# A change to a kernel

A Trainium2 kernel in raw Bass. Each change is traced through the code before it is run; then its result is given, and at the end why.

## The kernel

This version passes the check below. Parts that the changes do not touch are left out, as marked.

~~~python
import math
from contextlib import ExitStack
import concourse.bass as bass
from concourse import mybir
ALU = mybir.AluOpType
ACT = mybir.ActivationFunctionType
AX = mybir.AxisListType
F32 = mybir.dt.float32
BF16 = mybir.dt.bfloat16
I32 = mybir.dt.int32
U32 = mybir.dt.uint32
P = 128
HEADS, HD = 16, 8
# ... lines 14 to 16 left out
PARTS = 3
# ... lines 18 to 23 left out
def decoder_layer(nc, t, out):
    B, S, D = t["x"].shape
    KEYS = t["ctx_1024"].shape[1]
    EXPERTS, _, FF3 = t["expert_w"].shape
    FF = FF3 // 3
    SF = t["shared_gateT"].shape[1]
    CH = SF // P
    TOK = B * S
    JP = 4
    NG = B // JP
    GT = JP * S
# ... lines 35 to 38 left out
    RING = 8
    TILES = TOK // P + EXPERTS
    SLOTS = TILES * P
    ROW = D + 4
    assert S == D == P and FF == P and HEADS * HD == D and GT == 512
    SCORE_SCALE = float(D) ** -0.5
    UNITS = ((0, 6), (6, 11), (11, 16))
    with ExitStack() as ctx:
        def sb(name, shape, dt=F32):
            return ctx.enter_context(nc.sbuf_tensor(name, shape, dt))
        def arena(name, size):
            start = nc.sbuf_base
            ctx.enter_context(nc.sbuf_tensor(name, [P, size // 4], F32))
            def phase():
                at = [start]
                def place(n, shape, dt=F32):
                    tile = nc.alloc_sbuf_tensor_at(n, shape, dt, offset=at[0])
# ... lines 56 to 58 left out
                    at[0] += -(-words * mybir.dt.size(dt) // 32) * 32
                    assert at[0] <= start + size, (n, at[0] - start)
# ... lines 61 to 63 left out
        def sem(name):
            return ctx.enter_context(nc.semaphore(name))
        bank = [ctx.enter_context(nc.psum_tensor(f"bank{i}", [P, 512], F32)) for i in range(8)]
# ... lines 67 to 69 left out
        routed = nc.dram_tensor("routed", (TOK + SLOTS, D), F32).ap()
        ident = sb("ident_s", [P, P])
# ... lines 72 to 76 left out
        before = sb("before_b", [P, P], BF16)
        ones_b = sb("ones_b", [P, P], BF16)
        expert_no = sb("expert_no", [P, EXPERTS])
        tile_no = sb("tile_no", [P, TILES])
        token_no = sb("token_no", [P, B], I32)
        slot_no = sb("slot_no_s", [P, TILES], I32)
# ... lines 83 to 88 left out
        map_w = sb("map_w", [P, 2, P])
        map_b = sb("map_b", [P, 2])
        fcw = sb("fcw", [P, 2, D])
        fcb = sb("fcb", [P, D])
        rw = sb("rw", [P, EXPERTS])
        sg = sb("sg", [P, SF])
        su = sb("su", [P, SF])
# ... lines 96 to 102 stand in the diff
        vals = sb("vals", [KEYS, B, HEADS, EX + 1])
        stats3 = sb("stats3", [P, B, 6])
        mv = sb("mv", [P, B, 2])
        std = sb("std", [P, B])
# ... lines 107 to 113 stand in the diff
                  "qres", "qmid", "qlo", "ctxTp", "ctxT", "zkp", "kf", "khi", "kres", "kmid", "klo", "vp", "v_ready",
                  "ap", "amax", "neg", "mhi", "mres", "mmid", "mlo", "mTp", "mT", "bp", "expd", "avp", "avs",
                  "ones_rows", "set", "v_cur", "tavp", "rden", "avn", "t2p", "t2", "fcp", "x2", "stat3", "mean3",
                  "xb2", "std3", "xn3", "h_kept", "hTp", "hT", "lgp", "lgT", "lgtp", "lg", "r_step", "oh", "rankp",
                  "escore", "sc_ready", "pos", "rows", "scat", "etile", "gup", "silu", "act", "downp", "x3", "tTp",
                  "tT", "tgup", "tsilu", "tact", "tyd", "ty", "res_add", "res_out"):
            s[n] = sem(n)
        x_in = [sem(f"x_in{i}") for i in range(2)]
        c_in = [sem(f"c_in{i}") for i in range(2)]
        parts_in = [sem(f"parts_in{i}") for i in range(NBUF)]
        m_in = [sem(f"m_in{i}") for i in range(NBUF)]
        q_sent = [[sem(f"q_sent{par}_{hf}") for hf in range(2)] for par in range(2)]
# ... lines 126 to 132 stand in the diff
            return isinstance(g, int) and g == 0
        def wait_on_copy(v, semaphore, value):
            v.wait_ge(semaphore, value)
            v.tensor_copy(carrier[:], eps[:])
        CONSTS = [(ident, "ident"), (headmask, "headmask"), (signs, "signs"), (signcol, "signcol"),
                  (before_f, "before"), (expert_no, "expert_no"), (tile_no, "tile_no"), (token_no, "token_no"), (slot_no, "slot_no"),
                  (map_w, "fm_wT"), (map_b[:, 0:1], "fm_b"), (m_col, "m_col"),
# ... lines 140 to 143 left out
        LATE = [(fcw, "fc_wT"), (rw, "router_wT"), (sg, "shared_gateT"), (su, "shared_upT"), (sd, "shared_downT")]
        def ap_of(a):
            return a if isinstance(a, bass.AP) else a[:]
        def sp_phase0(sp):
            sp.dma_start(xs[:, 0:JP], x_seq(0)).then_inc(x_in[0], 16)
            for dst, name in CONSTS:
                sp.dma_start(ap_of(dst), t[name]).then_inc(s["const_in"], 16)
            for dst, name in ROWS_BCAST:
                sp.dma_start(dst, t[name].rearrange("(o f) -> o f", o=1).broadcast_to([P, D])).then_inc(s["const_in"], 16)
        N_CONST = 16 * (len(CONSTS) + len(ROWS_BCAST))
        def dve_phase0(v):
# ... lines 155 to 157 left out
            v.wait_ge(s["const_in"], N_CONST)
            v.tensor_copy(ident_b[:], ident[:]).then_inc(s["cast"], 1)
            v.tensor_copy(before[:], before_f[:]).then_inc(s["cast"], 1)
            v.tensor_tensor(map_w[:], map_w[:], signs[:], ALU.mult).then_inc(s["map_ready"], 1)
            v.tensor_tensor(map_b[:, 1:2], map_b[:, 0:1], signcol[:], ALU.mult).then_inc(s["map_ready"], 1)
            v.wait_ge(s["esc"], 1)
            v.tensor_scalar(inv_scale[:, 1:2], inv_scale[:, 0:1], 1.0, None, ALU.add).then_inc(s["esc_dve"], 1)
            v.wait_ge(s["esc_dve"], 1)
            v.reciprocal(inv_scale[:, 2:3], inv_scale[:, 1:2]).then_inc(s["esc_dve"], 1)
        def act_phase0(a):
            a.wait_ge(s["const_in"], N_CONST)
            a.activation(inv_scale[:, 0:1], m_col[:], ACT.Exp, scale=-1.0).then_inc(s["esc"], 1)
            a.wait_ge(s["esc_dve"], 2)
# ... lines 171 to 182 left out
        xnT = [sb1(f"xnT{i}", [P, GT]) for i in range(2)]
# ... lines 184 to 187 left out
        qT = sb1("qT", [P, GT])
        mt = sb1("mt", [P, GT])
        mw = sb1("mw", [P, GT])
        xn2 = [sb1(f"xn2_{i}", [P, JP, D]) for i in range(2)]
        def sp_phase1(sp):
            sp.dma_start(seqs(xs, 1), x_seq(1)).then_inc(x_in[1], 16)
            with sp.Fori(1, NG // 2) as g2:
                for par in range(2):
                    sp.wait_ge(x_in[par], g2 * 16)
                    sp.dma_start(seqs(xs, g2 * 2 + par), x_seq(g2 * 2 + par)).then_inc(x_in[par], 16)
        def loop1(eng, step):
            def group(g2, k):
                if isinstance(g2, int):
                    g = g2 * 2 + k
                    return (g, g % 2, g // 2) if 0 <= g < NG else None
                return (g2 * 2 + k, k % 2, g2 + k // 2)
            def at(g2, k):
                step(group(g2, k + 3), group(g2, k + 2), group(g2, k + 1), group(g2, k))
            for i in range(-3, 0):
                at(0, i)
            with eng.Fori(0, NG // 2 - 2) as g2:
                at(g2, 0)
                at(g2, 1)
            for i in range(NG - 4, NG):
                at(0, i)
        def x_of(g, j):
            return xs[:, bass.ds(g * JP + j, 1)].rearrange("p o f -> p (o f)")
        def dve_phase1(v):
# ... lines 216 to 223 left out
            def scale_and_bias(g, k, std_s, rstd_s, bias_s):
# ... lines 225 to 227 left out
                v.scalar_tensor_tensor(out=ln_bias[k][:], in0=ln_mv[k][:, :, 0], scalar=-1.0, in1=ln_rstd[k][:],
                                       op0=ALU.mult, op1=ALU.mult).then_inc(s[bias_s], 1)
            def step(first, front, middle, back):
                if first:
                    g, par, g2 = first
                    v.wait_ge(x_in[par], g2 * 16 + 16)
                    statistics(g, 0, "stat1", "mean1")
                if middle:
                    g, par, _ = middle
                    v.wait_ge(s["sq1"], g + 1)
                    v.tensor_reduce(ss[:], sq[:].rearrange("p j (h d) -> p (j h) d", d=HD), AX.X, ALU.add).then_inc(s["ss1"], 1)
# ... lines 239 to 245 left out
                if back:
# ... lines 247 to 249 left out
                    x_g = seqs(xs, g).rearrange("p j f -> p (j f)")
                    v.tensor_tensor(x_g, bank[7][:], x_g, ALU.add).then_inc(s["x1"], 1)
# ... lines 252 to 254 left out
                if front:
                    g, par, _ = front
                    for j in range(JP):
                        v.wait_ge(s["qkvp"], g * JP + (j + 1))
                        v.tensor_tensor(qkv[par][:, j], bank[1 + j][:, 0:3 * D], bqkv[:], ALU.add).then_inc(s["qkv1"], 1)
                if middle:
                    g, par, _ = middle
                    v.wait_ge(s["kvp"], g + 1)
                    v.scalar_tensor_tensor(out=mt[:].rearrange("p (j f) -> p j f", j=JP),
                                           in0=bank[6][:].rearrange("p (j f) -> p j f", j=JP), scalar=inv_scale[:, 3:4],
                                           in1=headmask[:].rearrange("p (o f) -> p o f", o=1).broadcast_to([P, JP, P]),
                                           op0=ALU.mult, op1=ALU.mult).then_inc(s["mt1"], 1)
            v.wait_ge(s["inv_ready"], 1)
            loop1(v, step)
        def act_phase1(a):
# ... lines 270 to 277 left out
            def step(first, front, middle, back):
                if front:
                    g, par, _ = front
                    a.wait_ge(s["xT1p"], g + 1)
                    a.copy(xnT[par][:], bank[0][:]).then_inc(s["xT1"], 1)
# ... lines 283 to 298 left out
                if middle:
                    g = middle[0]
                    a.wait_ge(s["qTp"], g + 1)
                    a.copy(qT[:], bank[5][:]).then_inc(s["qT1"], 1)
                if back:
                    g = back[0]
                    a.wait_ge(s["xT2p"], g + 1)
                    a.copy(xT[:, bass.ds(g * GT, GT)], bank[7][:]).then_inc(s["xT2"], 1)
                if middle:
                    g = middle[0]
                    a.wait_ge(s["mwp"], g + 1)
                    a.copy(mw[:], bank[6][:]).then_inc(s["mw1"], 1)
            a.wait_ge(s["set"], 1)
            loop1(a, step)
        def pool_phase1(p):
            def step(first, front, middle, back):
                if middle:
                    g, par, _ = middle
                    p.wait_ge(s["rn1"], g + 1)
                    for j in range(JP):
                        qk = qkv[par][:, j, 0:2 * D].rearrange("p (h d) -> p h d", d=HD)
                        r = rn[:, j * 2 * HEADS:(j + 1) * 2 * HEADS].rearrange("p (h o) -> p h o", o=1).broadcast_to([P, 2 * HEADS, HD])
                        p.tensor_tensor(qk, qk, r, ALU.mult).then_inc(s["qkn1"], 1)
                if first:
                    g = first[0]
                    p.wait_ge(s["xn1"], g + 1)
                    p.tensor_tensor(seqs(xs, g), seqs(xs, g),
                                    bo[:].rearrange("p (o f) -> p o f", o=1).broadcast_to([P, JP, D]), ALU.add).then_inc(s["xb1"], 1)
            p.wait_ge(s["const_in"], N_CONST)
            loop1(p, step)
        def pe_phase1(pe):
            def step(first, front, middle, back):
# ... lines 331 to 338 left out
                if front:
                    g, par, _ = front
                    pe.wait_ge(s["xn1"], g + 1)
                    for j in range(JP):
                        i = pe.transpose(bank[0][:, j * P:(j + 1) * P], xn[par][:, j], ident[:])
                    i.then_inc(s["xT1p"], 1)
                    pe.wait_ge(s["xT1"], g + 1)
                    if not is_first(g):
# ... lines 347 to 350 left out
                if middle:
                    g, par, _ = middle
                    for j in range(JP):
                        pe.wait_ge(s["qkn1"], g * JP + (j + 1))
                        i = pe.transpose(bank[5][:, j * P:(j + 1) * P], qkv[par][:, j, 0:D], ident[:])
# ... lines 356 to 360 left out
                if back:
                    g, par, _ = back
                    pe.wait_ge(s["xn2"], g + 1)
                    for j in range(JP):
                        i = pe.transpose(bank[7][:, j * P:(j + 1) * P], xn2[par][:, j], ident[:])
# ... lines 366 to 372 left out
            pe.wait_ge(s["const_in"], N_CONST)
# ... lines 374 to 376 left out
        qf = [[qkv[par][:].rearrange("p j f -> p (j f)")[:, hf * GT:(hf + 1) * GT] for hf in range(2)] for par in range(2)]
        kf = [[sb2(f"kf{par}_{hf}", [P, JK])[:] for hf in range(2)] for par in range(2)]
        qpart = [[sb2(f"qpart{par}_{hf}", [P, PARTS, GT], BF16) for hf in range(2)] for par in range(2)]
        kpart = [[sb2(f"kpart{par}_{hf}", [P, PARTS, JK], BF16) for hf in range(2)] for par in range(2)]
        res_q = [sb2(f"res_q{hf}", [P, GT]) for hf in range(2)]
        res_k = [sb2(f"res_k{hf}", [P, JK]) for hf in range(2)]
        def loop2(eng, body):
            for par in range(2):
                body(par, par, 0)
            with eng.Fori(1, NG // 2) as g2:
                for par in range(2):
                    body(g2 * 2 + par, par, g2)
        def sp_phase2(sp, prefetch):
# ... lines 390 to 393 left out
            def body(g, par, g2):
                for hf in range(2):
                    heads = slice(hf * HALF, (hf + 1) * HALF)
                    sp.wait_ge(s["klo"], g * 2 + (hf + 1))
                    for a in range(PARTS):
                        sp.dma_start(kparts[a, :, heads, bass.ds(g * JK, JK)].rearrange("e h t -> h e t"),
                                     kpart[par][hf][:, a]).then_inc(k_sent[par][hf], 16)
                for hf in range(2):
                    heads = slice(hf * HALF, (hf + 1) * HALF)
                    sp.wait_ge(s["qlo"], g * 2 + (hf + 1))
                    sp.dma_start(qparts[heads, :, :, bass.ds(g * GT, GT)].rearrange("h e a t -> (h e) a t"),
                                 qpart[par][hf][:]).then_inc(q_sent[par][hf], 16)
            with sp.Fori(0, NG // 2 - 1) as g2:
                for par in range(2):
                    sp.wait_ge(s["ctxTp"], g2 * 2 + (par + 1))
# ... lines 409 to 419 left out
        def pe_phase2(pe):
            def body(g, par, g2):
                first = is_first(g)
                pe.wait_ge(c_in[par], g2 * 16 + 16)
                for j in range(JP):
                    i = pe.transpose(bank[0][:, j * KEYS:(j + 1) * KEYS], ctx_s[par][:, j], ident[0:KEYS, 0:KEYS])
                i.then_inc(s["ctxTp"], 1)
                pe.wait_ge(s["ctxT"], g + 1)
                if not first:
                    pe.wait_ge(s["khi"], g * 2)
                for hf in range(2):
                    pe.matmul(bank[1 + hf][:, 0:JK], map_w[:, hf], ctxT[:], start=True, stop=True).then_inc(s["zkp"], 1)
                if not first:
                    pe.wait_ge(s["qhi"], g * 2)
                for hf in range(2):
                    pe.matmul(bank[3 + hf][:], map_w[:, hf], xT[:, bass.ds(g * GT, GT)],
                              start=True, stop=True).then_inc(s["zqp"], 1)
                pe.wait_ge(s["kf"], g * 2 + 2)
                if not first:
                    pe.wait_ge(s["v_ready"], g * 2)
                for hf in range(2):
                    for j in range(JP):
                        i = pe.transpose(bank[5 + j // 2][0:KEYS, (j % 2) * 2 * P + hf * P:(j % 2) * 2 * P + (hf + 1) * P],
                                         kf[par][hf][:, j * KEYS:(j + 1) * KEYS], ident[:])
                i.then_inc(s["vp"], 1)
            pe.wait_ge(s["xT2"], NG)
            loop2(pe, body)
        def act_phase2(a):
            def features(g, par, g2, hf, z, f, part, zp, f_done, hi_done, lo, sent, loads):
# ... lines 449 to 452 left out
                if not (isinstance(g, int) and g < 2):
                    a.wait_ge(sent, g2 * (16 * loads))
                a.activation(part[:, 0], z, ACT.Exp, bias=map_b[:, 1:2]).then_inc(s[hi_done], 1)
            def body(g, par, g2):
                a.wait_ge(s["ctxTp"], g + 1)
                a.copy(ctxT[:], bank[0][:, 0:JK]).then_inc(s["ctxT"], 1)
                for hf in range(2):
                    features(g, par, g2, hf, bank[1 + hf][:, 0:JK], kf[par][hf], kpart[par][hf],
                             "zkp", "kf", "khi", "klo", k_sent[par][hf], PARTS)
                for hf in range(2):
                    features(g, par, g2, hf, bank[3 + hf][:], qf[par][hf], qpart[par][hf],
                             "zqp", "qf", "qhi", "qlo", q_sent[par][hf], 1)
                a.wait_ge(s["vp"], g + 1)
                for jj in range(2):
                    a.copy(vals[:, bass.ds(g * JP + 2 * jj, 2), :, 0:EX],
                           bank[5 + jj][0:KEYS].rearrange("p (j h e) -> p j h e", j=2, e=EX)).then_inc(s["v_ready"], 1)
            a.wait_ge(s["map_ready"], 2)
            loop2(a, body)
        def dve_phase2(v):
            def body(g, par, g2):
                if not is_first(g):
                    v.wait_ge(s["qlo"], g * 2)
                for hf in range(2):
                    v.wait_ge(s["qhi"], g * 2 + (hf + 1))
                    v.tensor_tensor(res_q[hf][:], qf[par][hf], qpart[par][hf][:, 0], ALU.subtract).then_inc(s["qres"], 1)
                for hf in range(2):
                    v.wait_ge(s["qres"], g * 2 + (hf + 1))
                    v.tensor_copy(qpart[par][hf][:, 1], res_q[hf][:]).then_inc(s["qmid"], 1)
                for hf in range(2):
                    v.wait_ge(s["qmid"], g * 2 + (hf + 1))
                    v.tensor_tensor(qpart[par][hf][:, 2], res_q[hf][:], qpart[par][hf][:, 1], ALU.subtract).then_inc(s["qlo"], 1)
            loop2(v, body)
        def pool_phase2(p):
            def body(g, par, g2):
                if not is_first(g):
                    p.wait_ge(s["klo"], g * 2)
                for hf in range(2):
                    p.wait_ge(s["khi"], g * 2 + (hf + 1))
                    p.tensor_tensor(res_k[hf][:], kf[par][hf], kpart[par][hf][:, 0], ALU.subtract).then_inc(s["kres"], 1)
                for hf in range(2):
                    p.wait_ge(s["kres"], g * 2 + (hf + 1))
                    p.tensor_tensor(kpart[par][hf][:, 1], res_k[hf][:], eps_p[:].broadcast_to([P, JK]), ALU.add).then_inc(s["kmid"], 1)
                for hf in range(2):
                    p.wait_ge(s["kmid"], g * 2 + (hf + 1))
                    p.tensor_tensor(kpart[par][hf][:, 2], res_k[hf][:], kpart[par][hf][:, 1], ALU.subtract).then_inc(s["klo"], 1)
            p.wait_ge(s["filled"], 16)
# ... lines 499 to 519 left out
        def loop3(eng, body, step_a):
# ... lines 521 to 523 left out
            with eng.Fori(0, NA // NBUF - 1) as g4:
# ... lines 525 to 528 left out
        def is_last(g, n=0):
            return isinstance(g, int) and g >= NA - n
        def load_parts(sp, g, r):
            for at, part, n in Q_RUNS:
                for i in range(n):
                    sp.dma_start(qst[r][(at + i) * EX:(at + i + 1) * EX],
                                 qparts[:, :, part, bass.ds(g * JA * S, JA * S)].rearrange("h e t -> e h t")).then_inc(parts_in[r], 16)
            for at, part, n in K_RUNS:
                sp.dma_start(kst[r][at * EX:(at + n) * EX],
                             kparts[part:part + n, :, :, bass.ds(g * JA * KEYS, JA * KEYS)].rearrange("a e h t -> (a e) h t")).then_inc(parts_in[r], 16)
        def sp_phase3(sp):
            def shift(g, r):
                sp.wait_ge(s["mT"], g + 1)
                for j in range(JA):
                    at = j * (PARTS + 1) * HEADS
                    sp.dma_start(qst[r][ROWS:SHIFT_ROWS, :, j * S:(j + 1) * S], mT[r % 2][at:at + PARTS * HEADS]).then_inc(m_in[r], 16)
            def step_a(g, r, gb):
                if g == 0:
                    shift(g, r)
                    load_parts(sp, 2, 2)
                    all_sent(sp, NG // 2)
            def body(g, r, gb):
                if not is_last(g, 3):
                    if not (is_first(g)):
                        sp.wait_ge(s["bp"], g * (4 * JA))
                    load_parts(sp, g + 3, (r + 3) % NBUF)
                if not is_last(g, 1):
                    shift(g + 1, (r + 1) % NBUF)
            loop3(sp, body, step_a)
        def pe_phase3(pe):
            def scores(g, r, j, u):
                h0, h1 = UNITS[u]
                n = j * len(UNITS) + u
                if not (is_first(g) and n < 2):
# ... lines 563 to 568 left out
            def turn_shift(g):
                if not is_first(g):
# ... lines 571 to 581 left out
            def attend(g, r, j, tails, ahead):
                for u in range(5):
                    if u < 4:
                        n = j * 4 + u
                        if not (is_first(g) and n < 2):
# ... lines 587 to 596 left out
                    if u > 0:
# ... lines 598 to 601 left out
                        if u == 1 and not (is_first(g) and j == 0):
# ... lines 603 to 614 left out
            def tail(g, j):
                def t1():
                    pe.wait_ge(s["avs"], g * JA + (j + 1))
                    for u in range(4):
                        i = pe.transpose(bank[6][:, u * P:(u + 1) * P], avs[:, u * P:(u + 1) * P], ident[:])
                    i.then_inc(s["tavp"], 1)
                def t2():
                    pe.wait_ge(s["avn"], g * JA + (j + 1))
                    for k in range(2):
                        i = pe.transpose(bank[7][:, k * P:(k + 1) * P], avn[:, k * HALF:(k + 1) * HALF].rearrange("p h e -> p (h e)"), ident[:])
# ... lines 625 to 631 left out
            def body(g, r, gb):
                pe.wait_ge(m_in[r], gb * (16 * JA) + 16 * JA)
                first = is_first(g)
                more = not is_last(g, 2)
                rn_, gn = (r + 2) % NBUF, (gb if r < 2 else gb + 1)
                def ahead(j):
                    def f(u):
                        if j == 0 and u == 0 and more:
                            pe.wait_ge(parts_in[rn_], gn * LOADS + LOADS)
                        if j == 0 and u == 3 and not is_last(g, 1):
                            turn_shift(g + 1)
                        if more and u < len(UNITS):
                            scores(g + 2, rn_, j, u)
                    return f
                attend(g, r, 0, [] if first else tail(g - 1, 1), ahead(0))
                attend(g, r, 1, tail(g, 0), ahead(1))
            pe.wait_ge(s["ones_rows"], 1 + NBUF)
            pe.wait_ge(s["weights_in"], 16 * len(LATE))
            pe.wait_ge(s["v_ready"], 2 * NG)
# ... lines 651 to 653 left out
        def dve_phase3(v):
# ... lines 655 to 663 left out
            def parts(g):
                v.wait_ge(s["amax"], g * (3 * JA) + 3 * JA)
                v.tensor_scalar(mx[:], mx[:], -1.0, None, ALU.mult).then_inc(s["neg"], 1)
# ... lines 667 to 674 left out
            def tail(g, j, stage):
                b = g * JA + j
                if stage == 1:
# ... lines 678 to 681 left out
                    v.tensor_tensor(avn[:], av[:, :, 0:EX], rden[:].rearrange("p (h o) -> p h o", o=1).broadcast_to([P, HEADS, EX]),
                                    ALU.mult).then_inc(s["avn"], 1)
                if stage == 2:
                    if is_first(g) and j == 0:
                        v.wait_ge(s["xb2"], 1)
                    v.wait_ge(s["fcp"], b + 1)
                    x_b = xs[:, bass.ds(b, 1)].rearrange("p o f -> p (o f)")
                    v.tensor_tensor(x_b, bank[5][:, 0:D], x_b, ALU.add).then_inc(s["x2"], 1)
                    wait_on_copy(v, s["x2"], b + 1)
                    v.bn_stats(stats3[:, bass.ds(b, 1)].rearrange("p o f -> p (o f)"), x_b).then_inc(s["stat3"], 1)
            def body(g, r, gb):
                first = is_first(g)
                more = not is_last(g, 2)
                for j in range(JA):
                    back = None if (first and j == 0) else ((g - 1, 1) if j == 0 else (g, 0))
                    if more:
                        maxima(g + 2, j * 3)
                        maxima(g + 2, j * 3 + 1)
                    if back:
                        tail(*back, 1)
                    if more:
                        maxima(g + 2, j * 3 + 2)
                    v.wait_ge(s["avp"], g * (4 * JA) + (4 * j + 4))
                    v.tensor_copy(avs[:], bank[4][:]).then_inc(s["avs"], 1)
                    if back:
                        tail(*back, 2)
                if more:
                    parts(g + 2)
# ... lines 710 to 713 left out
        def act_phase3(a):
            def copy_shift(g, r):
                a.wait_ge(s["mTp"], g + 1)
                a.copy(mT[r % 2][:], bank[5][:, 256:256 + S // 2].bitcast(BF16)).then_inc(s["mT"], 1)
# ... lines 718 to 720 left out
            def body(g, r, gb):
                first = is_first(g)
                for j in range(JA):
                    back = None if (first and j == 0) else (g * JA + j - 1)
                    for u in range(4):
                        n = j * 4 + u
                        a.wait_ge(s["bp"], g * (4 * JA) + (n + 1))
                        if not (first and n < 2):
                            a.wait_ge(s["avp"], g * (4 * JA) + (n - 1))
                        a.activation(prob[u % 2][:].rearrange("p c t -> p (c t)"), bank[2 + u % 2][0:KEYS], ACT.Exp,
                                     scale=SCORE_SCALE).then_inc(s["expd"], 1)
                        if j == 0 and u == 2 and not is_last(g, 1):
                            copy_shift(g + 1, (r + 1) % NBUF)
                        if u == 3 and back is not None:
                            a.wait_ge(s["t2p"], back + 1)
                            a.copy(avnT[:], bank[7][:, 0:2 * P]).then_inc(s["t2"], 1)
            loop3(a, body, step_a)
            a.wait_ge(s["t2p"], B)
            a.copy(avnT[:], bank[7][:, 0:2 * P]).then_inc(s["t2"], 1)
        def pool_phase3(p):
            p.wait_ge(s["v_ready"], 2 * NG)
# ... lines 742 to 745 left out
            p.wait_ge(s["xn2"], NG)
            p.tensor_tensor(xs[:], xs[:], fcb[:].rearrange("p (o f) -> p o f", o=1).broadcast_to([P, B, D]),
                            ALU.add).then_inc(s["xb2"], 1)
            with p.Fori(1, B // (2 * JA)) as i:
# ... lines 750 to 752 left out
        sb4 = late()
        N_LG = B * EXPERTS
        h_rows = sb4("h_rows", [P, B, ROW])
        lgT = [sb4(f"lgT{i}", [EXPERTS, GT]) for i in range(2)]
        lg = sb4("lg_s", [P, N_LG])
        best = sb4("best", [P, B])
        wrk = sb4("wrk", [P, N_LG])
        low = sb4("low", [P, B])
        oh = sb4("oh_s", [P, N_LG])
        oh_b = sb4("oh_b", [P, N_LG], BF16)
        tot = sb4("tot", [P, N_LG])
        cum = sb4("cum", [P, N_LG])
        onesf = sb4("onesf", [P, N_LG])
        cnt = sb4("cnt", [P, EXPERTS])
        cnt_i = sb4("cnt_i", [P, EXPERTS], I32)
        tiles_f = sb4("tiles_f", [P, EXPERTS])
        tile_end = sb4("tile_end", [P, EXPERTS])
        adj = sb4("adj", [P, EXPERTS])
        esc = sb4("esc_s", [P, B])
        score = sb4("score_s", [P, B])
        posf = sb4("posf", [P, B])
        pos = sb4("pos_s", [P, B], I32)
        owner_w = sb4("owner_w", [P, TILES, EXPERTS])
        owner_f = sb4("owner_f", [P, TILES])
        owner = sb4("owner", [P, TILES], I32)
        s_g = [sb4(f"s_g{i}", [P, GT]) for i in range(2)]
        act = [sb4(f"act{i}", [P, GT]) for i in range(CH)]
        sb5 = early()
        t_row = [sb5(f"t_row{i}", [P, ROW]) for i in range(RING)]
        t_w = [sb5(f"t_w{i}", [P, FF3]) for i in range(RING)]
        t_hT = [sb5(f"t_hT{i}", [P, P]) for i in range(2)]
        t_sg = [sb5(f"t_sg{i}", [P, P]) for i in range(2)]
# ... lines 785 to 791 stand in the diff
            return ap.rearrange("p (o m) -> p o m", o=1).broadcast_to([P, n, ap.shape[1]])
        def dve_phase4(v):
            def step(i):
                steps[0] += 1
                i.then_inc(s["r_step"], 1)
                v.wait_ge(s["r_step"], steps[0])
            steps = [0]
            def gated(g, c):
                v.wait_ge(s["silu"], g * CH + (c + 1))
                v.tensor_tensor(act[c][:], bank[BK_UP[c % 2]][:], s_g[c % 2][:], ALU.mult).then_inc(s["act"], 1)
            def add_down(g, par):
                v.wait_ge(s["downp"], g + 1)
                x_g = seqs(xs, g).rearrange("p j f -> p (j f)")
                v.tensor_tensor(x_g, bank[BK_DOWN[par]][:], x_g, ALU.add).then_inc(s["x3"], 1)
# ... lines 806 to 811 left out
            for g in range(NG):
# ... lines 813 to 815 left out
                for j in range(JP):
                    b = g * JP + j
                    i = v.tensor_scalar(xn[g % 2][:, j], xs[:, b], mv[:, b, 0:1], rstd[:, b:b + 1], ALU.subtract, ALU.mult)
                i.then_inc(s["xn3"], 1)
            v.wait_ge(s["lgtp"], NG)
# ... lines 821 to 826 left out
            v.tensor_copy(esc[:], best[:]).then_inc(s["lg"], 1)
            step(v.tensor_tensor(wrk3, lg3, bc(best[:], EXPERTS), ALU.is_equal))
            step(v.scalar_tensor_tensor(out=wrk3, in0=wrk3, scalar=-float(EXPERTS), in1=rep(expert_no[:], B),
                                        op0=ALU.mult, op1=ALU.add))
# ... lines 831 to 835 left out
            step(v.tensor_scalar(esc[:], score[:], 1.0, None, ALU.add))
            v.reciprocal(posf[:], esc[:]).then_inc(s["sc_ready"], 1)
# ... lines 838 to 842 left out
            step(v.tensor_tensor_scan(out=cum[:], data0=onesf[:], data1=tot[:], initial=0.0, op0=ALU.mult, op1=ALU.add))
# ... lines 844 to 847 left out
            step(v.tensor_scalar(cnt[:], cnt[:], float(P - 1), None, ALU.add))
# ... lines 849 to 851 left out
            step(v.tensor_tensor_scan(out=tile_end[:], data0=onesf[:, 0:EXPERTS], data1=tiles_f[:], initial=0.0,
                                      op0=ALU.mult, op1=ALU.add))
            step(v.tensor_tensor(adj[:], tile_end[:], tiles_f[:], ALU.subtract))
            step(v.scalar_tensor_tensor(out=adj[:], in0=adj[:], scalar=float(P), in1=first, op0=ALU.mult, op1=ALU.subtract))
            gated(0, 3)
            step(v.tensor_tensor(tot3, tot3, bc(adj[:], B), ALU.add))
            step(v.tensor_tensor(wrk3, bank[BK_RANK][:].rearrange("p (b n) -> p b n", n=EXPERTS),
                                 tot[:].rearrange("p (n b) -> p b n", b=B), ALU.add))
            step(v.tensor_tensor(wrk[:], wrk[:], oh[:], ALU.mult))
            step(v.tensor_reduce(low[:], wrk3, AX.X, ALU.add))
            v.tensor_copy(pos[:], low[:]).then_inc(s["pos"], 1)
            gated(1, 0)
            step(v.tensor_tensor(owner_w[:], rep(tile_end[:], TILES), bc(tile_no[:], EXPERTS), ALU.is_le))
            step(v.tensor_reduce(owner_f[:], owner_w[:], AX.X, ALU.add))
            step(v.tensor_scalar(owner_f[:], owner_f[:], float(EXPERTS - 1), None, ALU.min))
            v.tensor_copy(owner[:], owner_f[:]).then_inc(s["etile"], 1)
            for c in range(1, CH):
# ... lines 869 to 919 stand in the diff
            for i in range(NG + 1):
                if i < NG:
                    a.wait_ge(s["hTp"], i + 1)
                    a.copy(xT[:, i * GT:(i + 1) * GT], bank[i % 2][:]).then_inc(s["hT"], 1)
                if i >= 1:
                    a.wait_ge(s["lgp"], i)
                    if i >= 3:
                        a.wait_ge(s["lgtp"], i - 2)
                    a.copy(lgT[(i - 1) % 2][:], bank[BK_LOGITS[i % 2]][0:EXPERTS]).then_inc(s["lgT"], 1)
            a.wait_ge(s["lg"], 1)
            a.activation(score[:], esc[:], ACT.Exp, scale=-1.0).then_inc(s["escore"], 1)
            def shared(g, par):
                for c in range(CH):
                    a.wait_ge(s["gup"], g * CH + (c + 1))
                    if not (is_first(g) and c < 2):
                        a.wait_ge(s["act"], g * CH + (c - 1))
                    a.activation(s_g[c % 2][:], bank[BK_GATE[c % 2]][:], ACT.Silu).then_inc(s["silu"], 1)
                    if isinstance(g, int):
                        n = g * CH + c
                        if n == 1:
                            a.wait_ge(s["sc_ready"], 1)
                            a.wait_ge(s["h_kept"], NG)
                        for b in range(max(n - 1, 0) * SCALED, min(n * SCALED, B)):
                            a.activation(h_rows[:, b, 0:D], h_rows[:, b, 0:D], ACT.Copy, scale=posf[:, b:b + 1]).then_inc(s["rows"], 1)
# ... lines 944 to 962 stand in the diff
            for r in range(RING):
                load_rows(r, r)
# ... lines 965 to 971 stand in the diff
            p.wait_ge(s["rows"], 1)
            p.tensor_copy(h_rows[:, :, D:D + 1].bitcast(I32).rearrange("p b o -> p (b o)"), token_no[:])
            for g in range(NG):
                p.wait_ge(s["xn3"], g + 1)
                p.tensor_copy(h_rows[:, g * JP:(g + 1) * JP, 0:D], xn[g % 2][:]).then_inc(s["h_kept"], 1)
            p.wait_ge(s["pos"], 1)
            p.wait_ge(s["rows"], 1 + B)
            p.wait_ge(s["filled"], 16)
            for b in range(B):
# ... lines 981 to 993 stand in the diff
                    pe.wait_ge(s["xn3"], i + 1)
                    if i >= 2:
                        pe.wait_ge(s["hT"], i - 1)
                    for j in range(JP):
                        m = pe.transpose(bank[i % 2][:, j * P:(j + 1) * P], xn[i % 2][:, j], ident[:])
                    m.then_inc(s["hTp"], 1)
                if 1 <= i <= NG:
                    pe.wait_ge(s["hT"], i)
                    pe.matmul(bank[BK_LOGITS[i % 2]][0:EXPERTS], rw[:], xT[:, (i - 1) * GT:i * GT], start=True, stop=True).then_inc(s["lgp"], 1)
                if i >= 2:
                    pe.wait_ge(s["lgT"], i - 1)
                    for j in range(JP):
                        b = (i - 2) * JP + j
                        m = pe.transpose(bank[BK_LG][:, b * EXPERTS:(b + 1) * EXPERTS], lgT[i % 2][:, j * P:(j + 1) * P], ident[0:EXPERTS, 0:EXPERTS])
                    m.then_inc(s["lgtp"], 1)
            def down(g, par, c):
                pe.wait_ge(s["act"], g * CH + (c + 1))
                for j in range(JP):
                    i = pe.matmul(bank[BK_DOWN[par]][:, j * D:(j + 1) * D], act[c][:, j * P:(j + 1) * P], sd[:, c],
                                  start=(c == 0 and j == 0), stop=(c == CH - 1), skip_group_check=True)
                if c == CH - 1:
                    i.then_inc(s["downp"], 1)
            def shared(g, par):
                first = is_first(g)
                for c in range(CH):
                    if not (first and c < 2):
                        pe.wait_ge(s["act"], g * CH + (c - 1))
                    pe.matmul(bank[BK_GATE[c % 2]][:], sg[:, c * P:(c + 1) * P], xT[:, bass.ds(g * GT, GT)], start=True, stop=True)
                    pe.matmul(bank[BK_UP[c % 2]][:], su[:, c * P:(c + 1) * P], xT[:, bass.ds(g * GT, GT)],
                              start=True, stop=True).then_inc(s["gup"], 1)
                    if c > 0:
                        down(g, par, c - 1)
                    elif not first:
                        down(g - 1, 1 - par, CH - 1)
                    if first and c == 1:
                        pe.wait_ge(s["oh"], 1)
# ... lines 1030 to 1060 stand in the diff
                for r in range(RING):
                    if again:
                        sp.wait_ge(s["tyd"], n0 + (r + 1 - RING))
# ... lines 1064 to 1080 stand in the diff
            sp.dma_start(out[g * JP:(g + 1) * JP].rearrange("b p f -> p b f"), xs[:, g * JP:(g + 1) * JP]).then_inc(s["res_out"], 16)
        fill = late()("fill", [P, TILES, ROW])
        def sp_fill(sp):
            sp.wait_ge(s["fill_set"], 2)
            sp.dma_start(sorted_in.rearrange("(p j) r -> p j r", p=P), fill[:]).then_inc(s["filled"], 16)
            for dst, name in LATE:
                sp.dma_start(ap_of(dst), t[name]).then_inc(s["weights_in"], 16)
        def pool_fill(p):
            p.memset(eps_p[:], 0.0)
            p.memset(fill[:], 0.0).then_inc(s["fill_set"], 1)
            p.wait_ge(s["const_in"], N_CONST)
            p.wait_ge(s["fill_set"], 1)
            p.tensor_copy(fill[:, :, D:D + 1].bitcast(I32).rearrange("p j o -> p (j o)"), slot_no[:]).then_inc(s["fill_set"], 1)
# ... lines 1094 to 1129 left out
def kernel(**inputs):
# ... lines 1131 to 1134 left out
    B, S, D = x.shape
# ... lines 1136 to 1154 left out
    arrays["ident"] = np.eye(P, dtype=f32)
# ... lines 1156 to 1175 left out
~~~

## The check

Each version is built for the chip and then run in the instruction-level simulator with its race detector on. The run must end, and the outputs must be finite and agree with the reference within bounds. A version can fail by a data race, a semaphore race, a deadlock, NaN or inf, wrong values, a read of memory that it has not written, or a refusal by the build. The simulator fills memory that was never written with NaN and refuses most reads of bytes that still belong to an earlier tile.

## Change 1, to the kernel above

~~~diff
--- before.py
+++ after.py
@@ -96,7 +96,6 @@
         sd = sb("sd", [P, CH, D])
         eps = sb("eps", [P, 1])
         eps_p = sb("eps_p", [P, 1])
-        carrier_p = sb("carrier_p", [P, 1])
         carrier = sb("carrier", [P, 1])
         xs = sb("xs", [P, B, D])
         xT = sb("xT", [P, TOK])
@@ -107,7 +106,7 @@
         rstd = sb("rstd", [P, B])
         xn = [sb(f"xn{i}", [P, JP, D]) for i in range(2)]
         s = {}
-        for n in ("const_in", "weights_in", "fill_set", "carried", "filled", "cast", "map_ready", "esc", "esc_dve",
+        for n in ("const_in", "weights_in", "fill_set", "filled", "cast", "map_ready", "esc", "esc_dve",
                   "inv_ready", "stat1", "mean1", "std1", "rstd1", "bias1", "xn1", "xT1p", "xT1", "qkvp", "qkv1",
                   "sq1", "ss1", "nrm1", "nmax1", "rn1", "qkn1", "qTp", "qT1", "kvp", "mt1", "mwp", "mw1", "yp",
                   "xb1", "x1", "stat2", "mean2", "std2", "rstd2", "bias2", "xn2", "xT2p", "xT2", "zqp", "qf", "qhi",
@@ -126,7 +125,7 @@
         k_sent = [[sem(f"k_sent{par}_{hf}") for hf in range(2)] for par in range(2)]
         t_in = [sem(f"t_in{i}") for i in range(RING)]
         t_out = [sem(f"t_out{i}") for i in range(RING)]
-        y_in = [sem(f"y_in{i}") for i in range(2)]
+        y_in = [sem(f"y_in{i}") for i in range(NG // 2)]
         def seqs(tile, g, n=JP):
             return tile[:, bass.ds(g * n, n)]
         def is_first(g):
@@ -785,7 +784,7 @@
         t_act = [sb5(f"t_act{i}", [P, P]) for i in range(2)]
         t_no = [sb5(f"t_no{i}", [P, 1], I32) for i in range(RING)]
         t_y = [sb5(f"t_y{i}", [P, D]) for i in range(RING)]
-        y_back = [sb4(f"y_back{i}", [P, JP, D]) for i in range(2)]
+        y_back = [sb4(f"y_back{i}", [P, 2 * JP, D]) for i in range(NG // 2)]
         def bc(ap, n):
             return ap.rearrange("p (m o) -> p m o", o=1).broadcast_to([P, ap.shape[1], n])
         def rep(ap, n):
@@ -869,51 +868,66 @@
                 gated(1, c)
                 if c == 1:
                     add_down(0, 0)
-            with v.Fori(1, NG // 2) as g2:
+            with v.Fori(1, ALONE // 2) as g2:
                 for k in range(2):
                     for c in range(CH):
                         gated(g2 * 2 + k, c)
                         if c == 1:
                             add_down(g2 * 2 + (k - 1), 1 - k)
-            add_down(NG - 1, 1)
+            add_down(ALONE - 1, 1)
+            def mixed_gated(m):
+                v.wait_ge(s["silu"], ALONE * CH + m + 1)
+                v.tensor_tensor(act[m % CH][:], bank[MIX_UP][:], s_g[m % 2][:], ALU.mult).then_inc(s["act"], 1)
+            def mixed_add(g):
+                v.wait_ge(s["downp"], g + 1)
+                x_g = seqs(xs, g).rearrange("p j f -> p (j f)")
+                v.tensor_tensor(x_g, bank[MIX_DOWN][:], x_g, ALU.add).then_inc(s["x3"], 1)
             def mul(n, r):
                 v.wait_ge(s["tsilu"], n + 1)
                 v.tensor_tensor(t_act[r % 2][:], bank[2 + r % 2][:, P:2 * P], t_sg[r % 2][:], ALU.mult).then_inc(s["tact"], 1)
             def leave(n, r, k):
                 v.wait_ge(s["tyd"], n + 1)
-                if not (isinstance(n, int) and n < RING):
+                if n >= RING:
                     v.wait_ge(t_out[r], k * 16)
                 v.tensor_copy(t_no[r][:], t_row[r][:, D:D + 1].bitcast(I32))
-                v.tensor_copy(t_y[r][:], bank[4 + r % 2][:, 0:D]).then_inc(s["ty"], 1)
+                v.tensor_copy(t_y[r][:], bank[TILE_DOWN[r % 2]][:, 0:D]).then_inc(s["ty"], 1)
             def body(n, r, k):
                 if not last_tile(n, 1):
                     mul(n + 1, (r + 1) % RING)
                 leave(n, r, k)
+                if mixed(n, 2) is not None:
+                    mixed_gated(mixed(n, 2))
+                if mixed(n, 5) is not None and mixed(n, 5) % CH == CH - 1:
+                    mixed_add(ALONE + mixed(n, 5) // CH)
             mul(0, 0)
-            loop_tiles(v, body)
+            loop_tiles(body)
             for g in range(NG):
-                v.wait_ge(y_in[g % 2], (g // 2 + 1) * 16)
-                v.tensor_tensor(xs[:, g * JP:(g + 1) * JP], xs[:, g * JP:(g + 1) * JP], y_back[g % 2][:], ALU.add).then_inc(s["res_add"], 1)
+                if g == 0:
+                    v.wait_ge(s["x3"], NG)
+                if g % 2 == 0:
+                    v.wait_ge(y_in[g // 2], 16)
+                v.tensor_tensor(xs[:, g * JP:(g + 1) * JP], xs[:, g * JP:(g + 1) * JP], seqs(y_back[g // 2], g % 2), ALU.add).then_inc(s["res_add"], 1)
         BK_GATE, BK_UP, BK_DOWN = (0, 1), (2, 7), (3, 4)
         BK_LOGITS, BK_LG = (2, 5), 6
         BK_RANK, BK_COUNT = 5, 6
         SCALED = -(-B // (2 * CH - 1))
+        ALONE = NG - 2
+        PACE = TILES // ((NG - ALONE) * CH)
+        MIX_GATE, MIX_UP, MIX_DOWN = 6, 7, 5
+        TILE_TURN, TILE_DOWN = 0, (1, 4)
         def loop_shared(eng, body):
             body(0, 0)
             body(1, 1)
-            with eng.Fori(1, NG // 2) as g2:
+            with eng.Fori(1, ALONE // 2) as g2:
                 for k in range(2):
                     body(g2 * 2 + k, k)
         def last_tile(n, lead):
-            return isinstance(n, int) and n >= TILES - lead
-        def loop_tiles(eng, body):
-            for n in range(RING):
-                body(n, n, 0)
-            with eng.Fori(1, TILES // RING - 1) as k:
-                for r in range(RING):
-                    body(k * RING + r, r, k)
-            for n in range(TILES - RING, TILES):
+            return n >= TILES - lead
+        def loop_tiles(body):
+            for n in range(TILES):
                 body(n, n % RING, n // RING)
+        def mixed(n, at):
+            return n // PACE if n % PACE == at else None
         def act_phase4(a):
             a.wait_ge(s["mean3"], 1)
             a.activation(std[:], mv[:, :, 1], ACT.Sqrt, bias=eps[:]).then_inc(s["std3"], 1)
@@ -944,19 +958,25 @@
             loop_shared(a, shared)
             def turned(n, r):
                 a.wait_ge(s["tTp"], n + 1)
-                a.copy(t_hT[r % 2][:], bank[0 + r % 2][:, 0:P]).then_inc(s["tT"], 1)
+                a.copy(t_hT[r % 2][:], bank[TILE_TURN][:, 0:P]).then_inc(s["tT"], 1)
             def gated(n, r):
                 a.wait_ge(s["tgup"], n + 1)
                 a.activation(t_sg[r % 2][:], bank[2 + r % 2][:, 0:P], ACT.Silu).then_inc(s["tsilu"], 1)
+            def mixed_silu(m):
+                a.wait_ge(s["gup"], ALONE * CH + m + 1)
+                a.wait_ge(s["act"], ALONE * CH + m - 1)
+                a.activation(s_g[m % 2][:], bank[MIX_GATE][:], ACT.Silu).then_inc(s["silu"], 1)
             def body(n, r, k):
                 if not last_tile(n, 2):
                     turned(n + 2, (r + 2) % RING)
                 if not last_tile(n, 1):
                     gated(n + 1, (r + 1) % RING)
-                if not (isinstance(n, int) and n < 2) and not last_tile(n, RING - 2):
+                if mixed(n, 2) is not None:
+                    mixed_silu(mixed(n, 2))
+                if n >= 2 and not last_tile(n, RING - 2):
                     load_rows(n + (RING - 2), (r + RING - 2) % RING)
             def load_rows(n, r):
-                if not (isinstance(n, int) and n < RING):
+                if n >= RING:
                     a.wait_ge(s["ty"], n - (RING - 1))
                 a.dma_start(t_row[r][:], sorted_in[bass.ds(n * P, P)]).then_inc(t_in[r], 16)
             a.wait_ge(s["scat"], B * 16)
@@ -965,7 +985,7 @@
             turned(0, 0)
             turned(1, 1)
             gated(0, 0)
-            loop_tiles(a, body)
+            loop_tiles(body)
         def pool_phase4(p):
             p.wait_ge(s["x2"], B)
             p.memset(h_rows[:, :, D:ROW], 0.0).then_inc(s["rows"], 1)
@@ -981,13 +1001,10 @@
                 p.indirect_dma_start(out=sorted_in, out_offset=bass.IndirectOffsetOnAxis(ap=pos[:, b:b + 1].bitcast(U32), axis=0),
                                      in_=h_rows[:, b], in_offset=None).then_inc(s["scat"], 16)
             def body(n, r, k):
-                if not is_first(n):
-                    p.wait_ge(s["carried"], n)
                 p.wait_ge(s["ty"], n + 1)
-                p.tensor_tensor(carrier_p[:], eps_p[:], eps_p[:], ALU.add).then_inc(s["carried"], 1)
                 p.indirect_dma_start(out=routed, out_offset=bass.IndirectOffsetOnAxis(ap=t_no[r][:].bitcast(U32), axis=0),
                                      in_=t_y[r][:], in_offset=None).then_inc(t_out[r], 16)
-            loop_tiles(p, body)
+            loop_tiles(body)
         def pe_phase4(pe):
             for i in range(NG + 2):
                 if i < NG:
@@ -1030,31 +1047,60 @@
                         pe.matmul(bank[BK_RANK][:], before[:], oh_b[:], start=True, stop=True)
                         pe.matmul(bank[BK_COUNT][:], ones_b[:], oh_b[:], start=True, stop=True).then_inc(s["rankp"], 1)
             loop_shared(pe, shared)
-            down(NG - 1, 1, CH - 1)
+            down(ALONE - 1, 1, CH - 1)
+            def mixed_gate(m):
+                pe.wait_ge(s["act"], ALONE * CH + m)
+                g = ALONE + m // CH
+                pe.matmul(bank[MIX_GATE][:], sg[:, (m % CH) * P:(m % CH + 1) * P], xT[:, g * GT:(g + 1) * GT], start=True, stop=True)
+            def mixed_up(m):
+                g = ALONE + m // CH
+                pe.matmul(bank[MIX_UP][:], su[:, (m % CH) * P:(m % CH + 1) * P], xT[:, g * GT:(g + 1) * GT],
+                          start=True, stop=True).then_inc(s["gup"], 1)
+            def mixed_down(m):
+                g, c = ALONE + m // CH, m % CH
+                pe.wait_ge(s["act"], ALONE * CH + m + 1)
+                if c == 0:
+                    pe.wait_ge(s["x3"], g)
+                for j in range(JP):
+                    i = pe.matmul(bank[MIX_DOWN][:, j * D:(j + 1) * D], act[c][:, j * P:(j + 1) * P], sd[:, c],
+                                  start=(c == 0 and j == 0), stop=(c == CH - 1), skip_group_check=True)
+                if c == CH - 1:
+                    i.then_inc(s["downp"], 1)
             def turn(n, r, k):
                 pe.wait_ge(t_in[r], k * 32 + 32)
-                i = pe.transpose(bank[0 + r % 2][:, 0:P], t_row[r][:, 0:D], ident[:])
+                if n >= 1:
+                    pe.wait_ge(s["tT"], n)
+                i = pe.transpose(bank[TILE_TURN][:, 0:P], t_row[r][:, 0:D], ident[:])
                 i.then_inc(s["tTp"], 1)
             def gate_up(n, r):
                 pe.wait_ge(s["tT"], n + 1)
-                if not (isinstance(n, int) and n < 2):
+                if n >= 2:
                     pe.wait_ge(s["tact"], n - 1)
+                if n == 1:
+                    pe.wait_ge(s["x3"], ALONE - 1)
                 pe.matmul(bank[2 + r % 2][:, 0:P], t_w[r][:, 0:FF], t_hT[r % 2][:], start=True, stop=True)
                 pe.matmul(bank[2 + r % 2][:, P:2 * P], t_w[r][:, FF:2 * FF], t_hT[r % 2][:], start=True, stop=True).then_inc(s["tgup"], 1)
             def body(n, r, k):
-                if not last_tile(n, 2):
-                    turn(n + 2, (r + 2) % RING, k + (r + 2) // RING)
                 if not last_tile(n, 1):
                     gate_up(n + 1, (r + 1) % RING)
+                if not last_tile(n, 2):
+                    turn(n + 2, (r + 2) % RING, (n + 2) // RING)
                 pe.wait_ge(s["tact"], n + 1)
-                if not (isinstance(n, int) and n < 2):
+                if n >= 2:
                     pe.wait_ge(s["ty"], n - 1)
-                pe.matmul(bank[4 + r % 2][:, 0:D], t_act[r % 2][:], t_w[r][:, 2 * FF:FF3], start=True, stop=True).then_inc(s["tyd"], 1)
-            pe.wait_ge(s["x3"], NG)
+                if n == 1:
+                    pe.wait_ge(s["x3"], ALONE)
+                pe.matmul(bank[TILE_DOWN[r % 2]][:, 0:D], t_act[r % 2][:], t_w[r][:, 2 * FF:FF3], start=True, stop=True).then_inc(s["tyd"], 1)
+                if mixed(n, 0) is not None:
+                    mixed_gate(mixed(n, 0))
+                if mixed(n, 1) is not None:
+                    mixed_up(mixed(n, 1))
+                if mixed(n, 4) is not None:
+                    mixed_down(mixed(n, 4))
             turn(0, 0, 0)
+            gate_up(0, 0)
             turn(1, 1, 0)
-            gate_up(0, 0)
-            loop_tiles(pe, body)
+            loop_tiles(body)
         def sp_phase4(sp):
             def load_ring(n0, again):
                 expert = [sp.value_load(owner[0:1, bass.ds(n0 + r, 1)], min_val=0, max_val=EXPERTS - 1) for r in range(RING)]
@@ -1064,17 +1110,15 @@
                     sp.dma_start(t_w[r][:], t["expert_w"][bass.ds(expert[r], 1)].rearrange("o h f -> (o h) f")).then_inc(t_in[r], 16)
             sp.wait_ge(s["etile"], 1)
             load_ring(0, False)
-            with sp.Fori(1, TILES // RING) as k:
+            for k in range(1, TILES // RING):
                 load_ring(k * RING, True)
             for r in range(RING):
                 sp.wait_ge(t_out[r], TILES // RING * 16)
             for g in range(NG):
-                if g >= 2:
-                    sp.wait_ge(s["res_add"], g - 1)
-                sp.dma_start(y_back[g % 2][:], routed[g * GT:(g + 1) * GT].rearrange("(j p) f -> p j f", p=P)).then_inc(y_in[g % 2], 16)
-                if g >= 1:
-                    store(sp, g - 1)
-            store(sp, NG - 1)
+                if g % 2 == 0:
+                    sp.dma_start(y_back[g // 2][:], routed[g * GT:(g + 2) * GT].rearrange("(j p) f -> p j f", p=P)).then_inc(y_in[g // 2], 16)
+            for g in range(NG):
+                store(sp, g)
             sp.wait_ge(s["res_out"], NG * 16)
         def store(sp, g):
             sp.wait_ge(s["res_add"], g + 1)
~~~

### Trace

1. Hunks in order.
- `carrier_p` and semaphore `carried` removed.
- `y_in` grows from 2 to `NG // 2` semaphores; `y_back` becomes `NG // 2` tiles of [P, 2·JP, D] in `sb4`.
- DVE phase 4: shared loop cut to `ALONE` groups; new `mixed_gated` (reads bank 7, `s_g`, writes `act`) and `mixed_add` (bank 5, `xs`); `leave` reads `TILE_DOWN`; final adds wait on `x3` and `y_in[g // 2]`.
- Constants: `ALONE`, `PACE`, MIX banks 6, 7, 5, `TILE_TURN` 0, `TILE_DOWN` (1, 4); `loop_tiles` unrolled.
- ACT: `turned` reads bank 0 only; new `mixed_silu` (bank 6).
- Pool: carrier instruction and the `carried` wait removed.
- PE: `mixed_gate/up/down`; `turn` waits on `tT`; `x3` waits moved; order changed.
- SP: ring loop unrolled; all `y_back` loads before the stores.

2. Sizes. B, EXPERTS and SF are not printed. `SCALED = ceil(B/(2·CH−1))` and `gated(0, 3)` fit CH = 4. `rankp` fills a whole bank from `oh_b[:]`, so B·EXPERTS = 512. If B = 32: NG = 8, EXPERTS = 16, TILES = 48, ALONE = 6, PACE = 48 // 8 = 6. Then m runs 0..7 and slots 0, 1, 2, 4, 5 all lie below 6. `Fori(1, 3)` covers groups 2..5. These numbers are inferred and used below.

3. Definition order: the constants sit after `dve_phase4` but are read when it is called, as `BK_UP` already is. `steps`, `mixed` and `loop_tiles` are likewise resolved at call time.

4. Bank 0, formerly `BK_GATE[0]`. The removed `pe.wait_ge(s["x3"], NG)` guarded the reuse. `turn(0)` now follows `down(5, 1, 3)`, which waits `act >= 24`. `gated(5,3)` waited `silu >= 24`, so ACT has finished reading banks 0 and 1, and DVE banks 2 and 7. Later turns wait `tT >= n`, the ACT copy out of bank 0. That copy writes `t_hT[n%2]`: `turned(n+2)` waits `tTp >= n+3`; PE issues `gate_up(n)` before `turn(n+2)`, and the Trainium skill, "TensorE: Matmul & The Clock Gate", states that matmuls start and end in program order. Ordered.

5. Banks 2, 3, 1, 4. `gate_up(0)` writes bank 2, free after `act >= 24`. `gate_up(1)` writes bank 3 = `BK_DOWN[0]`, last read by `add_down(4, 0)`, which makes `x3` 5; the wait is `x3 >= ALONE − 1 = 5`. Tile 0's down writes bank 1, free by step 4. Tile 1 writes bank 4, read by `add_down(5, 1)`, `x3` = 6; the wait is `x3 >= 6`. Later tiles wait `ty >= n − 1`. Each reuse has its line.

6. Mixed chunk m = 0. PE after tile 0: `mixed_gate(0)` waits `act >= 24`, writes bank 6. Banks 5 and 6 held rank and count; DVE read bank 5 before `gated(1,0)`, whose `act` increments PE has waited on; the read of bank 6 is in lines left out. After tile 1: `mixed_up(0)` writes bank 7, `gup` = 25. ACT in body 2: waits `gup >= 25`, `act >= 23`, writes `s_g[0]`, last read by chunk 22, which makes `act` 23. DVE in body 2: waits `silu >= 25`, writes `act[0]`. Its last reader is `down(5,1,0)`, completed before `gup` = 25 in PE order. PE body 4: `mixed_down(0)` waits `act >= 25` and `x3 >= 6`.

7. Middle and last chunks. m = 3: gate at tile 18 waits `act >= 27`, meaning `mixed_gated(2)` is done, so both the Silu read of bank 6 and the DVE read of bank 7 are finished; `mixed_up` follows in PE order. Down at tile 22, `downp` = 7; DVE at tile 23 runs `mixed_add(6)`, waits `downp >= 7`, `x3` = 7. m = 4: down at tile 28 waits `x3 >= 7` before restarting bank 5. m = 7: tiles 42, 43, 44, 46; `mixed_add(7)` at tile 47, `x3` = 8 = NG. Accumulation in bank 5: only c = 0, j = 0 has `start`; nothing else writes bank 5 between chunks, so later columns overwrite on cleared bits and then add. No ACT/DVE pair shares a bank: 6 versus 7, and banks 2/3 are chained by `tsilu`.

8. Deadlock? ACT body 2: `turned(4)` needs PE body 2's turn, which needs `tT >= 4` from ACT body 1. `gated(3)` needs `gate_up(3)`, waiting `tT >= 4` and `tact >= 2` (DVE body 0). `mixed_silu(0)` needs PE body 1. DVE body 2: `mul(3)` needs ACT body 2, `leave(2)` needs PE body 2, whose wait `tact >= 3` comes from DVE body 1. PE body 4 needs DVE body 2. `load_rows(n+6)` waits `ty >= n − 1`, earlier work. Prologue: `turn(0)`, `gate_up(0)` on `tT >= 1`, `turn(1)` on `tT >= 1`; ACT's `turned(0)` supplies it. Every wait points backwards.

9. Earlier start of the tile phase against aliased memory. `sb5 = early()` tiles (`t_hT`, `t_sg`, `t_act`) reuse the early arena, while `xT`, `xs`, `sg`, `su`, `sd` are permanent and `act`, `s_g` are `sb4`. No mixed operand shares bytes with `sb5`.

10. Final adds. `mixed_add(7)` and the add for g = 7 both touch `xs` on DVE; the new `v.wait_ge(s["x3"], NG)` orders them. `y_in[i]` gets one DMA each, waited at 16. `seqs(y_back[g//2], g%2)` selects rows 0..3 or 4..7, matching `routed[g·512:(g+2)·512]` split as j = 8. `y_back` loads follow the `t_out` waits at 48/8·16 = 96. Space: `y_back` grows from 4 KiB to 16 KiB per partition in the late arena. The arena also held `fill` (48·132·4 = 25 KiB) and `sb4` totals roughly 67 KiB; its size is left out, so the assert cannot be checked. Semaphores rise by one net.

11. Pool's removed carrier. The scatter reads `t_no[r]` and `t_y[r]`. `t_no` is written by a `tensor_copy` without increment, followed by the `t_y` copy with `ty`; that pairing is unchanged, and the wait `ty >= n + 1` now precedes the DMA directly. `carried` only guarded `carrier_p`. The carrier held a register-valued wait inside `Fori`; values are now constants. `t_out[r]`: the next DMA on slot r follows `leave(n+8)`, which waits `t_out[r] >= k·16`, so one is in flight per semaphore.

12. SP's unrolled ring: six rounds of eight `value_load`s instead of two traced rounds, up to 48 register values. Whether registers are freed between rounds, the Trainium skill does not say. `t_in[r]` waits `(n+2)//RING·32 + 32` equal the old values; reloads are gated by `tyd` and `ty` as before.

13. Weighing. No race, cycle or wrong index follows from the printed lines. The riskiest new access is the reuse of banks 3 and 4 once the `x3 >= NG` wait is gone, closed by `x3 >= ALONE − 1` and `x3 >= ALONE`. Open risks are build-side: SP registers and the late arena's size. The forecast is a pass.

Verdict before the run: it passes the check (chance of passing: 66 in 100).

### Result

The version passed the check. It also gave the right result on a Trainium2 chip.

## Why change 1 passed

A near version failed with a data race:

~~~text
RaceCondition: Single-core race (core 0)
READ(xs) without proper synchronization with prior op WRITE(xs) which is DVE instruction #961, but this READ is only synchronized with DVE instructions through #960.
Prior Instruction I-6190 : DVE TensorTensor wait:S[downp]>=8 out=[dt.float32@xs_set+3584:[[4096, 128], [1, 512]]] in=[dt.float32@bank5_set:[[512, 128], [1, 512]], dt.float32@xs_set+3584:[[4096, 128], [1, 512]]] op=AluOpType.add  update:S[x3]++1
Current Instruction I-6202 : DVE TensorTensor out=[dt.float32@xs_set+3584:[[4096, 128], [1, 512]]] in=[dt.float32@xs_set+3584:[[4096, 128], [1, 512]], dt.float32@y_back3_182_set+512:[[1024, 128], [1, 512]]] op=AluOpType.add  update:S[res_add]++1
~~~

From that version to this one:

~~~diff
--- before.py
+++ after.py
@@ -903,4 +903,6 @@
             loop_tiles(body)
             for g in range(NG):
+                if g == 0:
+                    v.wait_ge(s["x3"], NG)
                 if g % 2 == 0:
                     v.wait_ge(y_in[g // 2], 16)
~~~

The tightest place is the end of `dve_phase4`. The change moves the last two shared groups into the tile loop, so `mixed_add` writes `seqs(xs, g)` for the last group just before the final adds, which read the same columns on DVE. Formerly PE's `pe.wait_ge(s["x3"], NG)` stood before the whole tile phase, and DVE's waits on `tyd` carried that order back to DVE; the change removes it.

The near version lacked a replacement. The message names the pair: I-6190 is `mixed_add` (`wait:S[downp]>=8`, input `bank5_set`, `xs_set+3584`, `x3` incremented); I-6202 is the final add of group 7 (3584 = 7·512), reading `y_back3` at +512. Its last wait upstream, `y_in[3]` at g = 6, counts the load of `routed` and does not cover the last increment of `x3`; the read was synchronized through #960, the write was #961.

The deciding rule comes from the message and from the Trainium skill, "VectorE: DVE Perf Modes": program order on DVE does not make a read-after-write safe. `v.wait_ge(s["x3"], NG)` at `g == 0` closes it, since `mixed_add` of group 7 brings `x3` to 8. The skill also reports that an intervening DVE op removed the stale read in its measurement, so harm from the near version on a chip is unclear (not run).

The trace in hindsight. The forecast was right. Step 10 held the deciding line: "the new `v.wait_ge(s["x3"], NG)` orders them", though step 13 ranked the bank 3 and 4 reuse as riskiest instead. Step 2 guessed the sizes; the message confirms NG = 8 (`downp>=8`) and B = 32 (row of 4096); CH = 4, EXPERTS = 16 and TILES = 48 stay inferred. Step 6 (read of bank 6), step 9 (arena aliasing) and step 10 (arena size) rested on left-out lines; step 11's account of the carrier's purpose was a guess. The build settles the arena-size and SP-register doubts of steps 10 and 12.

To carry over. When a change delays the last write to a buffer and removes the cross-engine wait that used to cover it, check whether a later instruction on the same engine reads those bytes, and find what now orders it after that write: a wait that covers it, such as one on the writer's own semaphore at its final count, or an explicit drain.
